# Layer-1 layer norm re-divided among VectorE, ScalarE and GpSimd, with the semaphores between them recounted

A Trainium2 kernel in raw Bass, reviewed for correctness before it was run.

## The reference

~~~python
import numpy as np
import jax
import jax.numpy as jnp
def _softmax(x, axis=-1):
    return jax.nn.softmax(x, axis=axis)
def _gelu(x):
    return jax.nn.gelu(x, approximate=True)
def _silu(x):
    return jax.nn.silu(x)
def _sigmoid(x):
    return jax.nn.sigmoid(x)
def _layernorm(x, axis=-1, eps=1e-05):
    m = jnp.mean(x, axis=axis, keepdims=True)
    v = jnp.var(x, axis=axis, keepdims=True)
    return (x - m) / jnp.sqrt(v + eps)
def _scatter_add(tgt, idx, src, axis=0):
    return tgt.at[idx].add(src)
def _segment_sum(src, seg, n):
    return jax.ops.segment_sum(src, seg, n)
kernel_name = 'mk_adj_resnorm_d1_adj_r2_8bceb8'
def setup_inputs(seed: int=0):
    np.random.seed(seed)
    _w = jnp.asarray
    def _rec_inputs():
        import jax
        import jax.numpy as jnp
        _gk = jax.random.key(seed)
        x = -0.0004039 + 1 * jax.random.normal(jax.random.fold_in(_gk, 1), (32, 256, 384), jnp.float32)
        _a = jax.random.bernoulli(jax.random.fold_in(_gk, 2), 0.0625, (32, 256, 256))
        _af = _a.astype(jnp.float32)
        adj = _af
        return (x, adj)
    x, adj = _rec_inputs()
    def _L0_gnn_setup():
        import jax, jax.numpy as jnp
        import numpy as np
        B, S, H, L = (32, 256, 384, 2)
        def _layer_norm(z, a, b, eps=0.001):
            mu = jnp.mean(z, axis=-1, keepdims=True)
            sigma = jnp.std(z, axis=-1, keepdims=True, ddof=1)
            return (z - mu) / (sigma + eps) * a + b
        key = jax.random.key(seed)
        ks = jax.random.split(key, 6)
        hidden_state = jax.random.normal(ks[0], (B, S, H), dtype=jnp.float32)
        adjacency_matrix = (jax.random.uniform(ks[1], (B, S, S)) < 0.2).astype(jnp.float32)
        W_left = 0.05 * jax.random.normal(ks[2], (L, H, H), dtype=jnp.float32)
        W_right = 0.05 * jax.random.normal(ks[3], (L, H, H), dtype=jnp.float32)
        W_lin = 0.05 * jax.random.normal(ks[4], (L, H, H), dtype=jnp.float32)
        b_lin = jnp.zeros((L, H), dtype=jnp.float32)
        ln_a = jnp.ones((L, H), dtype=jnp.float32)
        ln_b = jnp.zeros((L, H), dtype=jnp.float32)
        return {'hidden_state': hidden_state, 'adjacency_matrix': adjacency_matrix, 'W_left': W_left, 'W_right': W_right, 'W_lin': W_lin, 'b_lin': b_lin, 'ln_a': ln_a, 'ln_b': ln_b}
    _L0_gnn_all = _L0_gnn_setup()
    _L0_gnn_in = {k: v for k, v in _L0_gnn_all.items() if k in ('W_left', 'W_right', 'W_lin', 'b_lin', 'ln_a', 'ln_b')}
    del _L0_gnn_all
    return {'x': x, 'adj': adj, 'L0_gnn_W_left': _L0_gnn_in['W_left'], 'L0_gnn_W_right': _L0_gnn_in['W_right'], 'L0_gnn_W_lin': _L0_gnn_in['W_lin'], 'L0_gnn_b_lin': _L0_gnn_in['b_lin'], 'L0_gnn_ln_a': _L0_gnn_in['ln_a'], 'L0_gnn_ln_b': _L0_gnn_in['ln_b']}
def reference(x, adj, L0_gnn_W_left, L0_gnn_W_right, L0_gnn_W_lin, L0_gnn_b_lin, L0_gnn_ln_a, L0_gnn_ln_b):
    import jax
    import jax.numpy as jnp
    def _L0_gnn_ref(hidden_state, adjacency_matrix, W_left, W_right, W_lin, b_lin, ln_a, ln_b):
        import jax, jax.numpy as jnp
        import numpy as np
        B, S, H, L = (32, 256, 384, 2)
        def _layer_norm(z, a, b, eps=0.001):
            mu = jnp.mean(z, axis=-1, keepdims=True)
            sigma = jnp.std(z, axis=-1, keepdims=True, ddof=1)
            return (z - mu) / (sigma + eps) * a + b
        temper = float(np.sqrt(H))
        adj = adjacency_matrix
        adj_tri = jnp.triu(adj, k=1)
        diag_mask = jnp.triu(adj, k=0) - adj_tri
        h = hidden_state
        for l in range(L):
            m_left = jnp.einsum('bsh,oh->bso', h, W_left[l])
            m_right = jnp.einsum('bsh,oh->bso', h, W_right[l])
            u_left = jnp.einsum('bih,bjh->bij', h, m_left) / temper
            u_right = jnp.einsum('bih,bjh->bij', h, m_right) / temper
            u = u_left * adj_tri + u_left * diag_mask + u_right * jnp.swapaxes(adj_tri, 1, 2)
            delta_exp_u = jnp.exp(u) * adj
            attention = delta_exp_u / (jnp.sum(delta_exp_u, axis=2, keepdims=True) + 1e-10)
            h_lin = jnp.einsum('bsh,oh->bso', h, W_lin[l]) + b_lin[l]
            ctx = jnp.matmul(attention, h_lin)
            h = jax.nn.relu(_layer_norm(ctx, ln_a[l], ln_b[l]))
        return h
    x = _layernorm(x + _L0_gnn_ref(x, adj, L0_gnn_W_left, L0_gnn_W_right, L0_gnn_W_lin, L0_gnn_b_lin, L0_gnn_ln_a, L0_gnn_ln_b), axis=-1)
    return x
_drawn_inputs = setup_inputs
def setup_inputs(seed=0):
    import zlib
    import numpy as np
    out = dict(_drawn_inputs(seed))
    spreads = {'L0_gnn_b_lin': (0.0, 0.1), 'L0_gnn_ln_a': (1.0, 0.2), 'L0_gnn_ln_b': (0.0, 0.1)}
    factors = {}
    for name, (base, spread) in spreads.items():
        noise = np.random.default_rng([zlib.crc32(name.encode()), seed]).standard_normal(out[name].shape)
        drawn = base * np.exp(spread * noise) if base else spread * noise
        out[name] = jnp.asarray(drawn.astype(out[name].dtype))
    for name, factor in factors.items():
        out[name] = (out[name] * factor).astype(out[name].dtype)
    return out
~~~

## The kernel before

This version passed the check below.

Parts that the change does not touch are left out, as marked.

~~~python
from contextlib import ExitStack
import concourse.bass as bass
from concourse import mybir
F32 = mybir.dt.float32
F32R = mybir.dt.float32r
ALU = mybir.AluOpType
ACT = mybir.ActivationFunctionType
P = 128
PAIR = 2
PHASES = 4
LN_EPS = 1e-3
SUM_EPS = 1e-10
OUT_EPS = 1e-5
PASSES = (("hi", "hi"), ("lo", "hi"), ("hi", "lo"))
class Slot:
    def __init__(self, pair, phase):
        self.pair, self.phase = pair, phase
        self.parity = phase % PAIR
        self.layer = phase // PAIR
        self.batch = pair * PAIR + self.parity
    @staticmethod
    def count(n):
# ... lines 23 to 37 left out
def build(nc, x, adj, w_left, w_right, w_lin, b_lin, ln_a, ln_b, out):
    B, S, H = x.shape
    L = w_left.shape[0]
    NS, NH = S // P, H // P
    assert S == 2 * P and H == 3 * P and L == 2 and B % PAIR == 0
    PAIRS = B // PAIR
    TEMPER = float(H) ** 0.5
    SCORES = 3 * P
    HL = H + 2
    WARM_UP = 28
    TILE = 32
    QUARTERS = P // TILE
    DDOF = (H / (H - 1.0)) ** 0.5
    with ExitStack() as ctx:
        def sb(name, shape, dt=F32):
            return ctx.enter_context(nc.sbuf_tensor(name, shape, dt))
        def bank(name, shape):
            return ctx.enter_context(nc.psum_tensor(name, shape, F32))
        def sem(name):
            return ctx.enter_context(nc.semaphore(name))
# ... lines 58 to 108 left out
        tr = bank("tr", [P, 2 * S])
        tr_bank = [tr[:, 0:S], ctx_ps[:, 0, 0:S], ctx_ps[:, 1, 0:S]]
        lin_bank = [[score[1][:, 0:H], ctx_ps[:, 0, 0:H], ctx_ps[:, 1, 0:H]], [proj[c][:, 0:H] for c in range(NH)]]
        w_loaded = [[sem(f"w{l}{n}_loaded") for n in ("right", "left", "lin")] for l in range(L)]
        bias_loaded = sem("bias_loaded")
        rows_loaded = sem("rows_loaded")
        x_loaded = [sem(f"x_loaded{p}") for p in range(PAIR)]
        adj_loaded = [sem(f"adj_loaded{p}") for p in range(PAIR)]
        adj_tiles_loaded = [sem(f"adj_tiles_loaded{p}") for p in range(PAIR)]
        x_res_loaded = [sem(f"x_res_loaded{p}") for p in range(PAIR)]
        stored = [sem(f"stored{p}") for p in range(PAIR)]
        stored_half = sem("stored_half")
        last_y = sem("last_y")
        last_half_ready = sem("last_half_ready")
        consts_ready = sem("consts_ready")
        ident_filled = sem("ident_filled")
        ones_ready = sem("ones_ready")
        wt_done = sem("wt_done")
        wt_hi_ready = sem("wt_hi_ready")
        wt_lo_ready = sem("wt_lo_ready")
        w_hi_ready = sem("w_hi_ready")
        w_lo_ready = sem("w_lo_ready")
        ht_hi_ready = sem("ht_hi_ready")
        ht_lo_ready = sem("ht_lo_ready")
        g_done = sem("g_done")
# ... lines 134 to 141 left out
        summed_ready = sem("summed_ready")
        exp_ready = sem("exp_ready")
        p_full_ready = sem("p_full_ready")
        p_hi_ready = sem("p_hi_ready")
        p_lo_ready = sem("p_lo_ready")
        ctx_done = sem("ctx_done")
        stats_ready = sem("stats_ready")
        sum_ready = sem("sum_ready")
        moments_ready = sem("moments_ready")
        std_ready = sem("std_ready")
        denom_ready = sem("denom_ready")
        inv_ready = sem("inv_ready")
        shift_ready = sem("shift_ready")
        normed_ready = sem("normed_ready")
        x_t_ready = sem("x_t_ready")
        adj_t_ready = sem("adj_t_ready")
        mask_ready = sem("mask_ready")
        transposed = sem("transposed")
        h_full_ready = sem("h_full_ready")
        weighted_ready = sem("weighted_ready")
        scaled_ready = sem("scaled_ready")
        rectified_ready = sem("rectified_ready")
        resid_ready = sem("resid_ready")
        out_stats_ready = sem("out_stats_ready")
        out_moments_ready = sem("out_moments_ready")
        out_var_ready = sem("out_var_ready")
        out_inv_ready = sem("out_inv_ready")
        out_shift_ready = sem("out_shift_ready")
        out_ready = sem("out_ready")
        def element(dram, b):
            size = dram.shape[1] * dram.shape[2]
            flat = dram.rearrange("b s h -> (b s h)")[bass.ds(b * size, size)]
            return flat.rearrange("(n p h) -> p n h", p=P, h=dram.shape[2])
        def tiles(dram, b, to, quarter):
# ... lines 176 to 197 left out
        LAST = Slot(PAIRS - 1, PHASES - 1)
        @block.sync
        def _(sp):
# ... lines 201 to 209 left out
            def first():
# ... lines 211 to 225 left out
                sp.dma_start(c_col[:, :], ln_b[0].rearrange("(k p) -> p k", p=P),
                             allow_slow_non_contiguous=True).then_inc(rows_loaded, 16)
                sp.dma_start(a_row[:, :], ln_a[1].partition_broadcast(P)).then_inc(rows_loaded, 16)
                sp.dma_start(c_row[:, :], ln_b[1].partition_broadcast(P)).then_inc(rows_loaded, 16)
            def store(s):
                ahead(sp, out, s.batch, s.done_batch(NS, NS))
                sp.wait_ge(out_ready, s.done_batch(NS, NS))
                sp.dma_start(element(out, s.batch), y[:, s.parity]).then_inc(stored[s.parity], 16)
            def load_residual(s):
                ahead(sp, x, s.batch, s.done_own(16, 0))
                sp.wait_ge(stored[s.parity], s.done_own(16, 0))
                sp.dma_start(x_res[:, s.parity], element(x, s.batch)).then_inc(x_res_loaded[s.parity], 16)
            def load_next(s):
                ahead(sp, x, s.batch + PAIR, s.done_batch(1, 1))
                ahead(sp, adj, s.batch + PAIR)
                sp.wait_ge(x_t_ready, s.done_batch(1, 1))
                sp.wait_ge(mask_ready, s.done_batch(1, 1))
                load_x(s.batch + PAIR, s.parity)
                load_adj(s.batch + PAIR, s.parity)
# ... lines 245 to 263 left out
        def _(pe):
            def transpose_lin(l, blocks):
                pe.wait_ge(w_loaded[l][2], 16)
                for k in blocks:
                    if l == 0:
                        pass
                    elif k < NS:
                        pe.wait_ge(hl_full_ready, k + 1)
                    else:
                        pe.wait_ge(g_lo_ready, k + 1)
                    for o in range(NH):
                        last = nc.tensor.transpose(lin_bank[l][k][:, o * P:(o + 1) * P],
                                                   w_stage[:, 2, o, k * P:(k + 1) * P], ident[:, :])
                    last.then_inc(wt_done, 1)
            def transpose_z(s):
                pe.wait_ge(normed_ready, s.shift(-2).done(NS, NS))
                pe.wait_ge(h_full_ready, s.done_batch(NH, 1 - NH))
                for k in range(NH):
                    for i in range(NS):
                        last = nc.tensor.transpose(tr_bank[k][:, i * P:(i + 1) * P],
                                                   z[:, i, k * P:(k + 1) * P], ident[:, :])
                    last.then_inc(transposed, 1)
            def project(s, c):
                if c < NS:
                    pe.wait_ge(hl_full_ready, s.done(NS, c + 1 - NS))
                if s.phase == 1 and isinstance(s.pair, int):
                    pe.wait_ge(wt_lo_ready, NH + c + 1)
                for w, at in ((wr, 0), (wl, S)):
                    for k in range(NH):
                        for n, (a, b) in enumerate(PASSES):
                            if c == 0 and at == 0 and n == 0:
                                pe.wait_ge(ht_hi_ready, s.done(NH, k + 1))
                            if c == 0 and n < 2:
                                part_ready = w_hi_ready if a == "hi" else w_lo_ready
                                pe.wait_ge(part_ready, (2 * s.layer + at // S) * NH + k + 1)
                            if c == 0 and at == 0 and n == 2:
                                pe.wait_ge(ht_lo_ready, s.done(NH, k + 1))
                            last = nc.tensor.matmul(proj[c][:, at:at + S],
                                                    w[a][:, s.layer, k, c * P:(c + 1) * P],
# ... lines 303 to 305 left out
            def linear(s, i):
                pe.wait_ge(g_lo_ready, s.done(NH, i + 1))
                for k in range(NH):
                    if i == 0:
                        pe.wait_ge(wt_lo_ready, NH * s.layer + k + 1)
                    for n, (a, b) in enumerate(PASSES):
                        last = nc.tensor.matmul(proj[i][:, 0:H], ht[a][:, s.parity, k, i * P:(i + 1) * P],
# ... lines 313 to 315 left out
            def scores(s, j):
                if j == 0:
                    pe.wait_ge(g_lo_ready, s.done(NH, NH))
                pe.wait_ge(masked_ready, s.done(NS, j + 1 - NS))
                for k in range(NH):
                    for n, (a, b) in enumerate(PASSES):
                        last = nc.tensor.matmul(score[j][:, 0:SCORES], ht[a][:, s.parity, k, j * P:(j + 1) * P],
                                                g[b][:, k, j * P:j * P + SCORES],
                                                start=(k == 0 and n == 0), stop=(k == NH - 1 and n == 2))
                last.then_inc(score_done, 1)
            def context(s):
                pe.wait_ge(hl_lo_ready, s.done(NS, NS))
                pe.wait_ge(normed_ready, s.done(NS, 0))
                nxt = s.shift(1)
                if s is not LAST and nxt.layer == 1:
                    pe.wait_ge(h_full_ready, nxt.done_batch(NH, NH))
                for j in range(NS):
                    pe.wait_ge(p_lo_ready, s.done(NS, j + 1))
                    for i in range(NS):
                        q = i if j == 0 else 1 - i
                        for n, (a, b) in enumerate(PASSES):
                            wide = HL if b == "hi" else H
                            last = nc.tensor.matmul(ctx_ps[:, i, 0:wide], pt[a][:, j, q * P:(q + 1) * P],
                                                    hl[b][:, s.parity, j, 0:wide],
                                                    start=(j == 0 and n == 0), stop=(j == NS - 1 and n == 2))
# ... lines 341 to 361 left out
            def first():
                pe.wait_ge(consts_ready, 1)
                for _ in range(WARM_UP):
                    nc.tensor.transpose(tr[:, 0:P], ident[:, :], ident[:, :])
                pe.wait_ge(ones_ready, PAIR * NS)
            def last():
                context(LAST)
            run_slots(pe, slot, first, last)
        @block.scalar
        def _(act):
            def take_w(l, n):
                w = (wr, wl)[n]
                act.wait_ge(w_loaded[l][n], 16)
                for k in range(NH):
                    nc.scalar.copy(w["hi"][:, l, k], w_stage[:, n, k]).then_inc(w_hi_ready, 1)
            def take_lin(l, blocks):
                for k in blocks:
                    act.wait_ge(wt_done, NH * l + k + 1)
                    nc.scalar.copy(wt["hi"][:, l, k, :], lin_bank[l][k]).then_inc(wt_hi_ready, 1)
            def take_h(s):
                act.wait_ge(score_done, s.done(NS, -NS))
                for k in range(NH):
                    if s.layer == 0:
                        act.wait_ge(x_t_ready, s.done_batch(1, 1))
                        nc.scalar.copy(ht["hi"][:, s.parity, k, :], x_t[:, s.parity, k, :]).then_inc(ht_hi_ready, 1)
                    else:
                        act.wait_ge(transposed, s.done_batch(NH, k + 1))
                        nc.scalar.activation(ht["hi"][:, s.parity, k, :], tr_bank[k], ACT.Relu,
                                             bias=c_col[:, k:k + 1],
                                             scale=a_col[:, k:k + 1]).then_inc(ht_hi_ready, 1)
                        act.wait_ge(ht_lo_ready, s.done(NH, k + 1 - NH))
                        nc.scalar.activation(h_full[:, k, :], tr_bank[k], ACT.Relu, bias=c_col[:, k:k + 1],
                                             scale=a_col[:, k:k + 1]).then_inc(h_full_ready, 1)
            def take_g(s, c):
                act.wait_ge(g_done, s.done(NH, c + 1))
                act.wait_ge(score_done, s.done(NS, 0))
                nc.scalar.copy(g["hi"][:, c, :], proj[c][:, :]).then_inc(g_hi_ready, 1)
            def take_hl(s, i):
                act.wait_ge(hl_full_ready, s.done(NS, i + 1))
                act.wait_ge(ctx_done, s.done(NS, -NS))
                nc.scalar.copy(hl["hi"][:, s.parity, i, 0:H], hl_full[:, i, :]).then_inc(hl_hi_ready, 1)
            def exponent(s, j):
                act.wait_ge(summed_ready, s.done(NS, j + 1))
                act.wait_ge(p_full_ready, s.done(NS, j + 1 - NS))
                nc.scalar.activation(expd[:, j, :], masked[:, j, 0:S], ACT.Exp,
                                     scale=1.0 / TEMPER).then_inc(exp_ready, 1)
            def normalise(s):
                if s.layer == 0:
                    act.wait_ge(transposed, s.done_batch(NH, 0))
                else:
                    act.wait_ge(x_res_loaded[s.parity], s.done_own(16, 16))
                for i in range(NS):
                    act.wait_ge(shift_ready, s.done(NS, i + 1))
                    nc.scalar.activation(z[:, i, :] if s.layer == 0 else y[:, s.parity, i, :], ctx_ps[:, i, 0:H],
                                         ACT.Identity, bias=shift[:, i:i + 1],
                                         scale=inv_std[:, i:i + 1]).then_inc(normed_ready, 1)
            def rectify(s):
                for i in range(NS):
                    yi = y[:, s.parity, i, :]
                    act.wait_ge(scaled_ready, s.done_batch(NS, i + 1))
                    nc.scalar.activation(yi, yi, ACT.Relu).then_inc(rectified_ready, 1)
            def finish_block(s, i):
                nc.scalar.activation(y[:, s.parity, i, :], y[:, s.parity, i, :], ACT.Identity,
                                     bias=out_shift[:, s.parity, i:i + 1],
                                     scale=out_inv[:, s.parity, i:i + 1]).then_inc(out_ready, 1)
            def finish(s):
                act.wait_ge(out_shift_ready, s.done_batch(1, 1))
                for i in range(NS):
                    finish_block(s, i)
            def slot(s, at_start, at_end):
                prev, before, nxt = s.shift(-1), s.shift(-2), s.shift(1)
                output_before = before.layer == 1 and not (isinstance(s.pair, int) and s.pair == 0)
# ... lines 434 to 438 left out
                if at_start:
                    take_lin(0, range(NH))
                take_g(s, 1)
                if isinstance(s.pair, int) and s.pair == 0 and s.phase == 1:
                    take_w(1, 1)
                    act.wait_ge(rows_loaded, 4 * 16)
                if output_before and s.phase == 1:
                    finish(before.shift(-1))
                if not at_start and prev.layer == 0:
                    normalise(prev)
                take_g(s, 2)
                if not at_start and prev.layer == 1:
                    normalise(prev)
                if not at_end:
                    take_h(nxt)
                take_hl(s, 0)
                take_hl(s, 1)
                if at_start:
                    take_lin(1, (0,))
                exponent(s, 0)
                if output_before and s.phase == 1:
                    finish(before)
                if at_start:
                    take_lin(1, (1, 2))
                    take_w(1, 0)
            def first():
                for quarter in range(NS, QUARTERS):
                    act.dma_start(*tiles(x, 0, x_tiles[:, 0], quarter)).then_inc(x_loaded[0], 16)
                act.dma_start(w_stage[:, 1], w_left[0].rearrange("(k p) h -> p k h", p=P)).then_inc(w_loaded[0][1], 16)
                act.wait_ge(consts_ready, 1)
                nc.scalar.copy(warm[:, :], ident[:, 0:1])
                take_h(Slot(0, 0))
                for n in range(2):
                    take_w(0, n)
            def last():
                exponent(LAST, 1)
                rectify(LAST.shift(-1))
                finish(LAST.shift(-1))
                act.wait_ge(out_shift_ready, LAST.done_batch(1, 1))
                finish_block(LAST, 0)
                act.wait_ge(out_ready, LAST.done_batch(NS, 1))
                act.dma_start(out[LAST.batch, 0:P], y[:, LAST.parity, 0]).then_inc(stored_half, 16)
            run_slots(act, slot, first, last)
        @block.vector
        def _(dve):
            def split_w(l, n):
                w = (wr, wl)[n]
                for k in range(NH):
# ... lines 487 to 489 left out
                    nc.vector.tensor_tensor(w["lo"][:, l, k], w_stage[:, n, k], w["hi"][:, l, k].bitcast(F32),
                                            ALU.subtract).then_inc(w_lo_ready, 1)
            def split_lin(l, blocks):
                for k in blocks:
                    dve.wait_ge(wt_hi_ready, NH * l + k + 1)
                    nc.vector.tensor_tensor(wt["lo"][:, l, k, :], lin_bank[l][k], wt["hi"][:, l, k, :].bitcast(F32),
                                            ALU.subtract).then_inc(wt_lo_ready, 1)
            def transpose_x(s):
                dve.wait_ge(x_loaded[s.parity], s.done_own(16 * QUARTERS, 16 * QUARTERS))
                nc.vector.transpose(x_t[:, s.parity].rearrange("p k s -> p (k s)"),
                                    x_tiles[:, s.parity].rearrange("p k s -> p (k s)")).then_inc(x_t_ready, 1)
            def transpose_adj(s):
                dve.wait_ge(adj_tiles_loaded[s.parity], s.done_own(16 * QUARTERS, 16 * QUARTERS))
                for j in range(NS):
                    for n in range(NS):
# ... lines 505 to 507 left out
            def split_h(s):
                for k in range(NH):
                    hi, lo = (ht[a][:, s.parity, k, :] for a in ("hi", "lo"))
                    if s.layer == 1:
                        dve.wait_ge(h_full_ready, s.done_batch(NH, k + 1))
                    dve.wait_ge(ht_hi_ready, s.done(NH, k + 1))
                    nc.vector.tensor_tensor(lo, h_full[:, k, :] if s.layer else x_t[:, s.parity, k, :], hi.bitcast(F32),
                                            ALU.subtract).then_inc(ht_lo_ready, 1)
            def split_g(s, c):
                dve.wait_ge(g_hi_ready, s.done(NH, c + 1))
                nc.vector.tensor_tensor(g["lo"][:, c, :], proj[c][:, :], g["hi"][:, c, :].bitcast(F32),
                                        ALU.subtract).then_inc(g_lo_ready, 1)
            def add_bias(s, i):
                dve.wait_ge(hl_done, s.done(NS, i + 1))
                dve.wait_ge(hl_lo_ready, s.done(NS, i + 1 - NS))
                nc.vector.tensor_tensor(hl_full[:, i, :], proj[i][:, 0:H], b_row[:, s.layer, :],
                                        ALU.add).then_inc(hl_full_ready, 1)
            def mask_scores(s, j):
                dve.wait_ge(score_done, s.done(NS, j + 1))
                dve.wait_ge(mask_ready, s.done_batch(1, 1))
                dve.wait_ge(exp_ready, s.done(NS, j + 1 - NS))
                nc.vector.tensor_tensor(masked[:, j, :], score[j][:, 0:SCORES], mask[:, s.parity, j, :],
                                        ALU.mult).then_inc(masked_ready, 1)
                dve.wait_ge(masked_ready, s.done(NS, j + 1))
                nc.vector.tensor_tensor(masked[:, j, 0:P], masked[:, j, 0:P], masked[:, j, 2 * P:3 * P],
                                        ALU.add).then_inc(summed_ready, 1)
            def weigh(s, j):
                dve.wait_ge(exp_ready, s.done(NS, j + 1))
                nc.vector.tensor_tensor(p_full[:, j, :], expd[:, j, :], adj_t[:, s.parity, j, :],
                                        ALU.mult).then_inc(p_full_ready, 1)
            def take_p(s, j):
                dve.wait_ge(p_full_ready, s.done(NS, j + 1))
                dve.wait_ge(ctx_done, s.done(NS, 0))
                nc.vector.tensor_copy(pt["hi"][:, j, :], p_full[:, j, :]).then_inc(p_hi_ready, 1)
            def split_p(s, j):
                dve.wait_ge(p_hi_ready, s.done(NS, j + 1))
                nc.vector.tensor_tensor(pt["lo"][:, j, :], p_full[:, j, :], pt["hi"][:, j, :].bitcast(F32),
                                        ALU.subtract).then_inc(p_lo_ready, 1)
            def norm_scalars(s):
                for i in range(NS):
                    dve.wait_ge(ctx_done, s.done(NS, i + 1))
                    nc.vector.bn_stats(stats[:, i, :], ctx_ps[:, i, 0:H]).then_inc(stats_ready, 1)
                    dve.wait_ge(stats_ready, s.done(NS, i + 1))
                    nc.vector.tensor_scalar(sum_eps[:, i:i + 1], ctx_ps[:, i, H:H + 1], LN_EPS, LN_EPS * SUM_EPS,
                                            ALU.mult, ALU.add).then_inc(sum_ready, 1)
                    nc.vector.bn_aggr(moments[:, i, :], stats[:, i, :]).then_inc(moments_ready, 1)
                if s is LAST:
                    centre(s)
                for i in range(NS):
                    dve.wait_ge(sum_ready, s.done(NS, i + 1))
                    dve.wait_ge(std_ready, s.done(NS, i + 1))
                    nc.vector.scalar_tensor_tensor(denom[:, i:i + 1], std[:, i:i + 1], DDOF, sum_eps[:, i:i + 1],
                                                   ALU.mult, ALU.add).then_inc(denom_ready, 1)
                    dve.wait_ge(denom_ready, s.done(NS, i + 1))
                    nc.vector.reciprocal(inv_std[:, i:i + 1], denom[:, i:i + 1]).then_inc(inv_ready, 1)
                    if s is not LAST:
                        dve.wait_ge(inv_ready, s.done(NS, i + 1))
                        nc.vector.scalar_tensor_tensor(shift[:, i:i + 1], moments[:, i, 0:1], -1.0,
                                                       inv_std[:, i:i + 1], ALU.mult,
                                                       ALU.mult).then_inc(shift_ready, 1)
            def centre(s):
                dve.wait_ge(moments_ready, s.done(NS, NS))
                dve.wait_ge(x_res_loaded[s.parity], s.done_own(16, 16))
                for i in range(NS):
                    nc.vector.scalar_tensor_tensor(y[:, s.parity, i, :], ctx_ps[:, i, 0:H], moments[:, i, 0:1],
                                                   a_row[:, :], ALU.subtract, ALU.mult).then_inc(last_y, 1)
            def scale(s):
                for i in range(NS):
                    yi = y[:, s.parity, i, :]
                    dve.wait_ge(inv_ready, s.done(NS, i + 1))
                    dve.wait_ge(last_y, i + 1)
                    nc.vector.scalar_tensor_tensor(yi, yi, inv_std[:, i:i + 1], c_row[:, :], ALU.mult,
                                                   ALU.add).then_inc(last_y, 1)
            def add_residual(s):
                for i in range(NS):
                    yi = y[:, s.parity, i, :]
                    dve.wait_ge(last_y, NS + i + 1)
                    nc.vector.scalar_tensor_tensor(yi, yi, 0.0, x_res[:, s.parity, i, :], ALU.max,
                                                   ALU.add).then_inc(resid_ready, 1)
            def measure(s, i):
                dve.wait_ge(resid_ready, s.done_batch(NS, i + 1))
                nc.vector.bn_stats(out_stats[:, i, :], y[:, s.parity, i, :]).then_inc(out_stats_ready, 1)
            def out_variance(s):
                for i in range(NS):
                    nc.vector.bn_aggr(out_moments[:, i, :], out_stats[:, i, :]).then_inc(out_moments_ready, 1)
                dve.wait_ge(out_moments_ready, s.done_batch(NS, NS))
                nc.vector.tensor_scalar(out_var[:, s.parity, :], out_moments[:, :, 1], OUT_EPS, None,
                                        ALU.add).then_inc(out_var_ready, 1)
                nc.vector.tensor_copy(out_mean[:, s.parity, :], out_moments[:, :, 0]).then_inc(out_var_ready, 1)
            def out_scalars(s):
                dve.wait_ge(out_inv_ready, s.done_batch(1, 1))
                nc.vector.scalar_tensor_tensor(out_shift[:, s.parity, :], out_mean[:, s.parity, :], -1.0,
                                               out_inv[:, s.parity, :], ALU.mult,
                                               ALU.mult).then_inc(out_shift_ready, 1)
            def slot(s, at_start, at_end):
                prev, before, nxt = s.shift(-1), s.shift(-2), s.shift(1)
# ... lines 604 to 638 left out
                if output_before:
                    dve.wait_ge(out_stats_ready, before.done_batch(NS, NS))
                add_bias(s, 1)
                if not at_end:
# ... lines 643 to 662 left out
            def last():
                before = LAST.shift(-1)
                dve.wait_ge(rows_loaded, 4 * 16)
                mask_scores(LAST, 1)
                weigh(LAST, 0)
                take_p(LAST, 0)
                weigh(LAST, 1)
                split_p(LAST, 0)
                take_p(LAST, 1)
                split_p(LAST, 1)
                for i in range(NS):
                    measure(before, i)
                dve.wait_ge(out_stats_ready, before.done_batch(NS, NS))
                out_variance(before)
                norm_scalars(LAST)
                out_scalars(before)
                scale(LAST)
                add_residual(LAST)
                for i in range(NS):
                    measure(LAST, i)
                dve.wait_ge(out_stats_ready, LAST.done_batch(NS, NS))
                out_variance(LAST)
                out_scalars(LAST)
                dve.wait_ge(out_shift_ready, LAST.done_batch(1, 1))
                yi = y[:, LAST.parity, 1, :]
                nc.vector.tensor_scalar(yi, yi, out_inv[:, LAST.parity, 1:2], out_shift[:, LAST.parity, 1:2],
                                        ALU.mult, ALU.add).then_inc(last_half_ready, 1)
            run_slots(dve, slot, first, last)
        @block.gpsimd
        def _(pool):
            def deviation(s):
                for i in range(NS):
                    pool.wait_ge(moments_ready, s.done(NS, i + 1))
                    pool.wait_ge(denom_ready, s.done(NS, i + 1 - NS))
                    nc.gpsimd.tensor_tensor(std[:, i:i + 1], moments[:, i, 1:2], half[:, i:i + 1],
                                            ALU.pow).then_inc(std_ready, 1)
            def out_deviation(s):
                pool.wait_ge(out_var_ready, s.done_batch(2, 2))
                nc.gpsimd.tensor_tensor(out_inv[:, s.parity, :], out_var[:, s.parity, :], neg_half[:, :],
                                        ALU.pow).then_inc(out_inv_ready, 1)
            def add_residual(s, i):
                yi = y[:, s.parity, i, :]
                pool.wait_ge(rectified_ready, s.done_batch(NS, i + 1))
                nc.gpsimd.tensor_tensor(yi, yi, x_res[:, s.parity, i, :], ALU.add).then_inc(resid_ready, 1)
            def split_hl(s, i):
                pool.wait_ge(hl_hi_ready, s.done(NS, i + 1))
                nc.gpsimd.tensor_tensor(hl["lo"][:, s.parity, i, 0:H], hl_full[:, i, :],
                                        hl["hi"][:, s.parity, i, 0:H].bitcast(F32),
                                        ALU.subtract).then_inc(hl_lo_ready, 1)
            def make_mask(s):
                m, a, at = mask[:, s.parity], adj_stage[:, s.parity], adj_t[:, s.parity]
                pool.wait_ge(adj_t_ready, s.done_batch(4, 4))
                pool.wait_ge(adj_loaded[s.parity], s.done_own(16, 16))
                pool.wait_ge(masked_ready, s.done(NS, -NS))
                diagonal = a.rearrange("p n (m q) -> p (n m) q", q=P)[:, 0::NS + 1, :]
                nc.gpsimd.tensor_tensor(m[:, :, 0:P], diagonal, later[:, :, :], ALU.mult)
                nc.gpsimd.tensor_tensor(m[:, :, 2 * P:3 * P], at[:, :, 0:P], not_later[:, :, :], ALU.mult)
                nc.gpsimd.tensor_copy(m[:, 0, P:2 * P], a[:, 0, P:2 * P])
                nc.gpsimd.tensor_copy(m[:, 1, P:2 * P], at[:, 1, P:2 * P]).then_inc(mask_ready, 1)
            def scale(s, i):
                yi = y[:, s.parity, i, :]
                pool.wait_ge(rows_loaded, 4 * 16)
                pool.wait_ge(normed_ready, s.done(NS, i + 1))
                nc.gpsimd.tensor_tensor(yi, yi, a_row[:, :], ALU.mult).then_inc(weighted_ready, 1)
                pool.wait_ge(weighted_ready, s.done_batch(NS, i + 1))
                nc.gpsimd.tensor_tensor(yi, yi, c_row[:, :], ALU.add).then_inc(scaled_ready, 1)
            def slot(s, at_start, at_end):
                prev, before = s.shift(-1), s.shift(-2)
                output = not at_start and prev.layer == 1
                output_before = before.layer == 1 and not (isinstance(s.pair, int) and s.pair == 0)
                if output_before:
                    for i in range(NS):
                        add_residual(before, i)
                if not at_start:
                    deviation(prev)
                if s.layer == 0:
                    make_mask(s)
                for i in range(NS):
                    if i == 1 and output_before and s.phase == 1:
                        out_deviation(before)
                    split_hl(s, i)
                    if output:
                        scale(prev, i)
                if output_before and s.phase == 0:
                    out_deviation(before)
                if at_start:
                    for k in range(NH):
                        pool.wait_ge(w_hi_ready, 2 * NH + k + 1)
                        nc.gpsimd.tensor_tensor(wr["lo"][:, 1, k], w_stage[:, 0, k], wr["hi"][:, 1, k].bitcast(F32),
                                                ALU.subtract).then_inc(w_lo_ready, 1)
            def first():
                nc.gpsimd.memset(ident[:, :], 1.0).then_inc(ident_filled, 1)
                pool.wait_ge(ident_filled, 1)
                nc.gpsimd.affine_select(out=ident[:, :], in_=ident[:, :], pattern=[[-1, P]], compare_op=ALU.is_equal,
                                        fill=0.0, base=0, channel_multiplier=1).then_inc(consts_ready, 1)
                nc.gpsimd.memset(half[:, :], 0.5)
                nc.gpsimd.memset(neg_half[:, :], -0.5)
                nc.gpsimd.memset(later[:, :, :], 1.0).then_inc(ident_filled, 1)
                nc.gpsimd.memset(not_later[:, :, :], 1.0).then_inc(ident_filled, 1)
                pool.wait_ge(ident_filled, 3)
                for j in range(NS):
                    nc.gpsimd.affine_select(out=later[:, j, :], in_=later[:, j, :], pattern=[[1, P]],
                                            compare_op=ALU.is_gt, fill=0.0, base=0,
                                            channel_multiplier=-1).then_inc(consts_ready, 1)
                    nc.gpsimd.affine_select(out=not_later[:, j, :], in_=not_later[:, j, :], pattern=[[-1, P]],
                                            compare_op=ALU.is_ge, fill=0.0, base=0,
                                            channel_multiplier=1).then_inc(consts_ready, 1)
                pool.wait_ge(consts_ready, 1 + 2 * NS)
            def last():
                for i in range(NS):
# ... lines 773 to 777 left out
_INS = ["x", "adj", "L0_gnn_W_left", "L0_gnn_W_right", "L0_gnn_W_lin", "L0_gnn_b_lin", "L0_gnn_ln_a", "L0_gnn_ln_b"]
def kernel(**inputs):
# ... lines 780 to 785 left out
    for name in _INS:
        a = _np.ascontiguousarray(inputs[name])
        arrays[f"in_{name}"] = a
        args.append(nc.dram_tensor(f"in_{name}", a.shape, _mybir.dt.from_np(a.dtype), kind="ExternalInput").ap())
    out = nc.dram_tensor("out_0", inputs["x"].shape, _mybir.dt.float32, kind="ExternalOutput").ap()
# ... lines 791 to 794 left out
~~~

## The change

The layer-1 normalisation used to leave PSUM through a ScalarE activation, and GpSimd then multiplied by the gain row and added the offset row. Now VectorE takes `(ctx - mean) * a_row` straight out of PSUM as soon as the moments exist, ScalarE multiplies by `inv_std`, and GpSimd only adds `c_row`. The PSUM banks are released at the centring step, without waiting for the deviation, and GpSimd loses one elementwise pass per block. Layer 0 keeps its activation path with semaphores counted per batch, and the last slot shares the new centring and its counters.

~~~diff
--- before.py
+++ after.py
@@ -117,9 +117,8 @@
         adj_tiles_loaded = [sem(f"adj_tiles_loaded{p}") for p in range(PAIR)]
         x_res_loaded = [sem(f"x_res_loaded{p}") for p in range(PAIR)]
         stored = [sem(f"stored{p}") for p in range(PAIR)]
         stored_half = sem("stored_half")
-        last_y = sem("last_y")
         last_half_ready = sem("last_half_ready")
         consts_ready = sem("consts_ready")
         ident_filled = sem("ident_filled")
         ones_ready = sem("ones_ready")
@@ -150,17 +149,18 @@
         moments_ready = sem("moments_ready")
         std_ready = sem("std_ready")
         denom_ready = sem("denom_ready")
         inv_ready = sem("inv_ready")
-        shift_ready = sem("shift_ready")
-        normed_ready = sem("normed_ready")
         x_t_ready = sem("x_t_ready")
         adj_t_ready = sem("adj_t_ready")
         mask_ready = sem("mask_ready")
         transposed = sem("transposed")
         h_full_ready = sem("h_full_ready")
-        weighted_ready = sem("weighted_ready")
+        shift_ready = sem("shift_ready")
+        normed_ready = sem("normed_ready")
+        centred_ready = sem("centred_ready")
         scaled_ready = sem("scaled_ready")
+        affine_ready = sem("affine_ready")
         rectified_ready = sem("rectified_ready")
         resid_ready = sem("resid_ready")
         out_stats_ready = sem("out_stats_ready")
         out_moments_ready = sem("out_moments_ready")
@@ -275,9 +275,9 @@
                         last = nc.tensor.transpose(lin_bank[l][k][:, o * P:(o + 1) * P],
                                                    w_stage[:, 2, o, k * P:(k + 1) * P], ident[:, :])
                     last.then_inc(wt_done, 1)
             def transpose_z(s):
-                pe.wait_ge(normed_ready, s.shift(-2).done(NS, NS))
+                pe.wait_ge(normed_ready, s.done_batch(NS, NS))
                 pe.wait_ge(h_full_ready, s.done_batch(NH, 1 - NH))
                 for k in range(NH):
                     for i in range(NS):
                         last = nc.tensor.transpose(tr_bank[k][:, i * P:(i + 1) * P],
@@ -324,9 +324,13 @@
                                                 start=(k == 0 and n == 0), stop=(k == NH - 1 and n == 2))
                 last.then_inc(score_done, 1)
             def context(s):
                 pe.wait_ge(hl_lo_ready, s.done(NS, NS))
-                pe.wait_ge(normed_ready, s.done(NS, 0))
+                before = s.shift(-1)
+                if before.layer == 0:
+                    pe.wait_ge(normed_ready, before.done_batch(NS, NS))
+                elif not (isinstance(s.pair, int) and s.pair == 0 and s.phase == 0):
+                    pe.wait_ge(centred_ready, before.done_batch(NS, NS))
                 nxt = s.shift(1)
                 if s is not LAST and nxt.layer == 1:
                     pe.wait_ge(h_full_ready, nxt.done_batch(NH, NH))
                 for j in range(NS):
@@ -405,21 +409,23 @@
                 act.wait_ge(p_full_ready, s.done(NS, j + 1 - NS))
                 nc.scalar.activation(expd[:, j, :], masked[:, j, 0:S], ACT.Exp,
                                      scale=1.0 / TEMPER).then_inc(exp_ready, 1)
             def normalise(s):
-                if s.layer == 0:
-                    act.wait_ge(transposed, s.done_batch(NH, 0))
-                else:
-                    act.wait_ge(x_res_loaded[s.parity], s.done_own(16, 16))
-                for i in range(NS):
-                    act.wait_ge(shift_ready, s.done(NS, i + 1))
-                    nc.scalar.activation(z[:, i, :] if s.layer == 0 else y[:, s.parity, i, :], ctx_ps[:, i, 0:H],
-                                         ACT.Identity, bias=shift[:, i:i + 1],
+                act.wait_ge(transposed, s.done_batch(NH, 0))
+                for i in range(NS):
+                    act.wait_ge(shift_ready, s.done_batch(NS, i + 1))
+                    nc.scalar.activation(z[:, i, :], ctx_ps[:, i, 0:H], ACT.Identity, bias=shift[:, i:i + 1],
                                          scale=inv_std[:, i:i + 1]).then_inc(normed_ready, 1)
+            def scale(s):
+                for i in range(NS):
+                    yi = y[:, s.parity, i, :]
+                    act.wait_ge(centred_ready, s.done_batch(NS, i + 1))
+                    act.wait_ge(inv_ready, s.done(NS, i + 1))
+                    nc.scalar.activation(yi, yi, ACT.Identity, scale=inv_std[:, i:i + 1]).then_inc(scaled_ready, 1)
             def rectify(s):
                 for i in range(NS):
                     yi = y[:, s.parity, i, :]
-                    act.wait_ge(scaled_ready, s.done_batch(NS, i + 1))
+                    act.wait_ge(affine_ready, s.done_batch(NS, i + 1))
                     nc.scalar.activation(yi, yi, ACT.Relu).then_inc(rectified_ready, 1)
             def finish_block(s, i):
                 nc.scalar.activation(y[:, s.parity, i, :], y[:, s.parity, i, :], ACT.Identity,
                                      bias=out_shift[:, s.parity, i:i + 1],
@@ -447,9 +453,9 @@
                 if not at_start and prev.layer == 0:
                     normalise(prev)
                 take_g(s, 2)
                 if not at_start and prev.layer == 1:
-                    normalise(prev)
+                    scale(prev)
                 if not at_end:
                     take_h(nxt)
                 take_hl(s, 0)
                 take_hl(s, 1)
@@ -550,39 +556,42 @@
                     dve.wait_ge(stats_ready, s.done(NS, i + 1))
                     nc.vector.tensor_scalar(sum_eps[:, i:i + 1], ctx_ps[:, i, H:H + 1], LN_EPS, LN_EPS * SUM_EPS,
                                             ALU.mult, ALU.add).then_inc(sum_ready, 1)
                     nc.vector.bn_aggr(moments[:, i, :], stats[:, i, :]).then_inc(moments_ready, 1)
-                if s is LAST:
+                if s.layer == 1:
                     centre(s)
                 for i in range(NS):
                     dve.wait_ge(sum_ready, s.done(NS, i + 1))
                     dve.wait_ge(std_ready, s.done(NS, i + 1))
+                    if s.shift(-1).layer == 1 and not (isinstance(s.pair, int) and s.pair == 0):
+                        dve.wait_ge(scaled_ready, s.shift(-1).done_batch(NS, NS))
                     nc.vector.scalar_tensor_tensor(denom[:, i:i + 1], std[:, i:i + 1], DDOF, sum_eps[:, i:i + 1],
                                                    ALU.mult, ALU.add).then_inc(denom_ready, 1)
                     dve.wait_ge(denom_ready, s.done(NS, i + 1))
                     nc.vector.reciprocal(inv_std[:, i:i + 1], denom[:, i:i + 1]).then_inc(inv_ready, 1)
-                    if s is not LAST:
+                    if s.layer == 0:
                         dve.wait_ge(inv_ready, s.done(NS, i + 1))
                         nc.vector.scalar_tensor_tensor(shift[:, i:i + 1], moments[:, i, 0:1], -1.0,
                                                        inv_std[:, i:i + 1], ALU.mult,
                                                        ALU.mult).then_inc(shift_ready, 1)
             def centre(s):
                 dve.wait_ge(moments_ready, s.done(NS, NS))
                 dve.wait_ge(x_res_loaded[s.parity], s.done_own(16, 16))
+                dve.wait_ge(rows_loaded, 4 * 16)
                 for i in range(NS):
                     nc.vector.scalar_tensor_tensor(y[:, s.parity, i, :], ctx_ps[:, i, 0:H], moments[:, i, 0:1],
-                                                   a_row[:, :], ALU.subtract, ALU.mult).then_inc(last_y, 1)
-            def scale(s):
+                                                   a_row[:, :], ALU.subtract, ALU.mult).then_inc(centred_ready, 1)
+            def scale_last(s):
                 for i in range(NS):
                     yi = y[:, s.parity, i, :]
                     dve.wait_ge(inv_ready, s.done(NS, i + 1))
-                    dve.wait_ge(last_y, i + 1)
+                    dve.wait_ge(centred_ready, s.done_batch(NS, i + 1))
                     nc.vector.scalar_tensor_tensor(yi, yi, inv_std[:, i:i + 1], c_row[:, :], ALU.mult,
-                                                   ALU.add).then_inc(last_y, 1)
-            def add_residual(s):
+                                                   ALU.add).then_inc(affine_ready, 1)
+            def add_residual_last(s):
                 for i in range(NS):
                     yi = y[:, s.parity, i, :]
-                    dve.wait_ge(last_y, NS + i + 1)
+                    dve.wait_ge(affine_ready, s.done_batch(NS, i + 1))
                     nc.vector.scalar_tensor_tensor(yi, yi, 0.0, x_res[:, s.parity, i, :], ALU.max,
                                                    ALU.add).then_inc(resid_ready, 1)
             def measure(s, i):
                 dve.wait_ge(resid_ready, s.done_batch(NS, i + 1))
@@ -675,10 +684,10 @@
                 dve.wait_ge(out_stats_ready, before.done_batch(NS, NS))
                 out_variance(before)
                 norm_scalars(LAST)
                 out_scalars(before)
-                scale(LAST)
-                add_residual(LAST)
+                scale_last(LAST)
+                add_residual_last(LAST)
                 for i in range(NS):
                     measure(LAST, i)
                 dve.wait_ge(out_stats_ready, LAST.done_batch(NS, NS))
                 out_variance(LAST)
@@ -718,20 +727,19 @@
                 nc.gpsimd.tensor_tensor(m[:, :, 0:P], diagonal, later[:, :, :], ALU.mult)
                 nc.gpsimd.tensor_tensor(m[:, :, 2 * P:3 * P], at[:, :, 0:P], not_later[:, :, :], ALU.mult)
                 nc.gpsimd.tensor_copy(m[:, 0, P:2 * P], a[:, 0, P:2 * P])
                 nc.gpsimd.tensor_copy(m[:, 1, P:2 * P], at[:, 1, P:2 * P]).then_inc(mask_ready, 1)
-            def scale(s, i):
+            def add_offset(s, i):
                 yi = y[:, s.parity, i, :]
                 pool.wait_ge(rows_loaded, 4 * 16)
-                pool.wait_ge(normed_ready, s.done(NS, i + 1))
-                nc.gpsimd.tensor_tensor(yi, yi, a_row[:, :], ALU.mult).then_inc(weighted_ready, 1)
-                pool.wait_ge(weighted_ready, s.done_batch(NS, i + 1))
-                nc.gpsimd.tensor_tensor(yi, yi, c_row[:, :], ALU.add).then_inc(scaled_ready, 1)
+                pool.wait_ge(scaled_ready, s.done_batch(NS, i + 1))
+                nc.gpsimd.tensor_tensor(yi, yi, c_row[:, :], ALU.add).then_inc(affine_ready, 1)
             def slot(s, at_start, at_end):
                 prev, before = s.shift(-1), s.shift(-2)
                 output = not at_start and prev.layer == 1
                 output_before = before.layer == 1 and not (isinstance(s.pair, int) and s.pair == 0)
                 if output_before:
+                    pool.wait_ge(p_lo_ready, prev.done(NS, NS))
                     for i in range(NS):
                         add_residual(before, i)
                 if not at_start:
                     deviation(prev)
@@ -741,9 +749,9 @@
                     if i == 1 and output_before and s.phase == 1:
                         out_deviation(before)
                     split_hl(s, i)
                     if output:
-                        scale(prev, i)
+                        add_offset(prev, i)
                 if output_before and s.phase == 0:
                     out_deviation(before)
                 if at_start:
                     for k in range(NH):
~~~

## The check

The check is the build for the chip, then a run in the instruction-level simulator with its race detector on. The run must end, and the outputs must be finite and agree with the reference within bounds. The ways it can end:

A. it passes
B. a data race: two accesses to the same memory (SBUF, PSUM or DRAM) that nothing orders, a PSUM bank conflict among them
C. a semaphore race: a wait that different increments can meet, or an increment or clear that is not ordered with a wait and can change what the wait sees
D. deadlock or hang: instructions wait on each other for ever, whether the build finds the cycle, the simulator stops, or the run times out
E. NaN or inf turns up in an output or on the way
F. wrong values: finite, but they differ from the reference by more than the check allows
G. a read of memory that was never written or still holds another tile's data, or an access out of bounds
H. the build refuses the kernel: no space, an operand or instruction that the hardware rules do not allow, or a check of the builder such as low-precision accumulation
I. the chip stops the program with an error

## The review, before the run

The helpers of `Slot` are hidden. Their uses imply `done` = (4·pair+phase)·n+e, `done_batch` = batch·n+e and `done_own` = pair·n+e.

**Counts.**
- `normed_ready` and `shift_ready` now rise only in layer 0, by 2 per batch. `transpose_z` waits `s.done_batch(NS, NS)`: for (pair,2) that is 4·pair+2, exactly after `normalise` of (pair,0). Safe.
- `centred_ready` has VectorE alone as producer, 2 per layer-1 slot, LAST included. `scale_last` waits for 63 and 64.
- `scaled_ready` reaches 62, because LAST does not use it. `norm_scalars(LAST)` waits for 30·2+2 = 62. Safe.
- `affine_ready` has two producers: GpSimd up to 62, then VectorE for LAST. `scale_last` follows `std_ready` of LAST, which GpSimd raises after its last `add_offset`. VectorE has also passed `measure(before, i)`, which follows ScalarE's `rectify` of (15,2). No wait can be met by the wrong increment.

**ctx_ps.** In `context`, slots of phases 1 and 2 wait for `normed_ready`, and phases 3 and 0 wait for `centred_ready`. Only (0,0) is exempt. For (0,3) the wait is 2, after (0,2) is centred.

After a layer-1 slot, the `sum_eps` read of `ctx_ps[:, i, H:H + 1]` is not chained through `sum_ready` by the new wait on `centred_ready` before PE overwrites the bank. It precedes `bn_aggr` on the same engine, and `centre` waits `moments_ready, s.done(NS, NS)`, so in-order completion covers it. `make_mask` already relies on this, with one increment on its fourth instruction.

`transpose_z` also writes these banks, but its data dependencies put it after layer-0 normalisation, and the following `context` waits for `h_full_ready`. It cannot meet `centre` in a bank.

**inv_std.** It is single-buffered, and `context` no longer waits for ScalarE's layer-1 read. The new wait on `scaled_ready` replaces that. Its exemption `s.pair == 0` lacks `s.phase == 0`, unlike the one in `context`, so an integer (0,3) would skip a real predecessor.

In the dynamic loop that slot would have a non-integer pair. Even if skipped, order holds. GpSimd in slot (1,0) runs `add_residual` of (0,2), after `rectified_ready`, `affine_ready` and `scaled_ready`, and only then `deviation` of (0,3). VectorE waits for that `std_ready` before the reciprocal.

**y and x_res.** `centre` waits `x_res_loaded[s.parity]`, whose DMA was issued after `stored` for the previous pair, so y is not overwritten while being stored. The chain centre → scale → add_offset → rectify → add_residual has one semaphore per hop. `a_row` and `c_row` are covered by `rows_loaded, 4 * 16` on both engines.

**Same-engine hazards.** The Trainium skill's VectorE page says program order does not make a read-after-write safe there. `moments`, `denom`, `inv_std` and y in the last slot each have their own wait.

**Deadlock.** The new `pool.wait_ge(p_lo_ready, prev.done(NS, NS))` needs VectorE to finish `split_p(prev, 1)` in the same slot without first waiting for GpSimd's `resid_ready`. `last()` does all of `split_p` before `measure(before, i)`. The slot body is hidden but should follow the same order, because `context(prev)` is critical. The other inputs of `p_lo_ready` (mask, scores, previous context) need GpSimd work from earlier slots only.

VectorE now blocks on the residual load. The previous pair's outputs finish in ScalarE's phase-1 slot and the first such wait is in phase 3, so the load should not depend on later VectorE work.

**Operands and numerics.** The PSUM `scalar_tensor_tensor` form already ran for LAST. Identity with a per-partition scale is already used, and a default bias appears with Exp and Relu. The algebra `(ctx-mean)·a·inv + c` is unchanged apart from rounding. No new buffer is read before it is written.

The place that deserves least trust is the `p_lo_ready` wait, because VectorE's slot order is hidden; next is the `inv_std` exemption.

A 0.81, B 0.06, C 0.02, D 0.07, E 0.005, F 0.015, G 0.005, H 0.01, I 0.005

Forecast: A.

## The result

The version passed the check.

## Which parts matter

Each of these was run through the same check:

- the change without its part at lines 409 to 451 (from `if s.layer == 0:`) of the kernel before: deadlocked ("DeadlockException: Deadlock detected! / simulate(): machine quiescent with 9 timeline(s) still parked — deadlock: /   core 0 I-1730: parked on SemWait { wait: SyncWait { sync_type: semaphore, id: 156, ant_name: Some("shift_ready"), wait_mode: sem_ge_reg, wait_value: None, wait_reg: Some("Activation_tmp_1693") }, receive_overhead_ns: 8 }")

## Why

The version passed, so no wait starved and the race detector found nothing in this run. The counts below rest on inferred readings: `done` is (4·pair+phase)·n+e, and `done_batch` is batch·n+e.

**The producers fell, so the waits had to fall with them.** VectorE now raises `shift_ready` only under `if s.layer == 0:`. ScalarE's `normalise` matches it with `act.wait_ge(shift_ready, s.done_batch(NS, i + 1))`, and layer 1 goes through `scale` instead.

The run without the ScalarE part at lines 409 to 451 decides this place. It deadlocked with a timeline parked on `shift_ready`. There the old `s.done(NS, i + 1)` and the old layer-1 `normalise(prev)` remain.

- The waiter stands in ScalarE's slot (0,3), after `take_g(s, 2)` and before `take_h(nxt)`. For `prev` = (0,2) it asks for 5, while (0,0) and (0,1) have raised only 4.
- The holder is VectorE's next raise, in `norm_scalars` of (1,0). That needs `ctx_done` of (1,0), hence the `take_h(nxt)` that ScalarE has not reached.

So ScalarE waits for VectorE, and VectorE waits for ScalarE. The message prints `wait_value: None`, so the trip is counted here, not shown. In that version `scaled_ready` also loses its only producer, while `add_offset`, `rectify` and `norm_scalars` wait on it. Nine timelines were parked and the printed text names one.

**PE's two waits on `normed_ready`.** `transpose_z` asks `s.done_batch(NS, NS)`: 4·pair+2 or 4·pair+4, as many as layer 0 supplies. The old form would ask 10 for (1,2), when at most 6 exist, because ScalarE reaches `normalise` of (1,1) only after `take_h` of (1,2), which waits for those transposes. The old wait in `context` would ask 6 for (0,3), when 4 exist. Either slip should park PE (not run).

**ctx_ps.** After a layer-1 slot, PE's next `context` waits `centred_ready` at `before.done_batch(NS, NS)`. Both centring reads are then complete. The `sum_eps` read comes before `bn_aggr` on VectorE, and `centre` waits `moments_ready, s.done(NS, NS)`. No run asks for one increment fewer. `context` also waits for `p_lo_ready`, which VectorE raises and which for LAST follows the centring of (15,2) in program order, so it is not shown that this wait alone protects the bank.

**y.** The hops are `centred_ready`, `scaled_ready`, `affine_ready`, `rectified_ready` and `resid_ready`. `centre` also waits `x_res_loaded[s.parity]`, whose DMA follows `stored`, so the previous pair's output has left y.

**Two producers of `affine_ready`.** GpSimd ends at 62, and VectorE adds 63 and 64 for LAST. VectorE has by then passed `measure(before, i)`, which lies behind GpSimd's 61 and 62.

**inv_std.** `dve.wait_ge(scaled_ready, s.shift(-1).done_batch(NS, NS))` orders ScalarE's read before the next reciprocal. A second path exists: in phases 0 and 1, GpSimd runs `add_residual(before, i)` before `deviation(prev)`, and the reciprocal lies behind `std_ready`. For slots served there the explicit wait looks redundant. For LAST, GpSimd's `last()` is left out.

**Not settled.** No run removes the `scaled_ready` wait, the `p_lo_ready` wait or the PE edits alone. The pass shows that `p_lo_ready` closes no cycle. It does not show whether correctness needs it; it may only move GpSimd's work in time.

## On a chip

The PSUM page of the Trainium skill says that two engines in one bank and quadrant at once raise an error and can corrupt data. After a layer-1 slot, the path through `centred_ready` keeps the `sum_eps` read of `ctx_ps` clear of PE's next write by VectorE's in-order execution, not by a wait on `sum_ready`; no chip run is shown. Whether the shorter GpSimd work gains time on a chip rests on nothing shown.

## The review in hindsight

The forecast was right. The deciding step was the recount under "Counts": "`normed_ready` and `shift_ready` now rise only in layer 0, by 2 per batch", set against `done_batch` in the waits. The run with the old ScalarE part shows that the change deadlocks if ScalarE's side is left behind.

The check of `affine_ready` was also sound. It showed that GpSimd's increments end before VectorE's begin, instead of only noting that the totals agree.

One point is right but stops short. On `inv_std` the review says "The new wait on `scaled_ready` replaces that", and uses the GpSimd path only to excuse (0,3). The same path, `add_residual(before, i)` ahead of `deviation(prev)` and then `std_ready`, covers every phase-0 and phase-3 predecessor pair that GpSimd's slot body serves. The exemption therefore deserved less suspicion than second place.

The `p_lo_ready` wait was a fair place for least trust, since VectorE's slot order is left out; the pass closes it.

## What to carry to other kernels

When a producer stops raising a semaphore on some trips, recount every wait on it in the new unit, on every engine. The run with ScalarE's old part left in place deadlocked with a timeline parked on such a semaphore. When a single buffer or PSUM bank is released earlier or by another engine, find each remaining reader and the wait that now stands between it and the next writer.
